# A change to a kernel

A Trainium2 kernel in raw Bass. Each change is traced through the code before it is run; then its result is given, and at the end why.

## The kernel

This version passes the check below.

~~~python
from contextlib import ExitStack
import numpy as np
import concourse.bass as bass
from concourse import mybir
F32 = mybir.dt.float32
BF16 = mybir.dt.bfloat16
ALU = mybir.AluOpType
ACT = mybir.ActivationFunctionType
AX = mybir.AxisListType
BN_EPS = 1e-5
OFFSET = 2.0 ** -18
PEDESTAL = OFFSET ** 2
BETA_BOUND = (1e-6 + PEDESTAL) ** 0.5
GAMMA_BOUND = PEDESTAL ** 0.5
SLOTS = 3
QUARTERS = 4
UP_LEFT, UP, UP_RIGHT, LEFT = range(4)
TAPS = 4
TAP_ROW = {UP_LEFT: 0, UP: 0, UP_RIGHT: 0, LEFT: 1}
TAP_FROM = {UP_LEFT: (0, -1), UP: (0, 0), UP_RIGHT: (1, 0), LEFT: (0, -1)}
TAP_TO = {UP_LEFT: (1, 0), UP: (0, 0), UP_RIGHT: (0, -1), LEFT: (1, 0)}
ACT_TAPS = ((UP,), (UP,), ())
PE_TAPS = ((), (), (UP, LEFT))
TAPS_UNIT = 3
FETCHES = (((0, 0), (0, 1), (0, 2)), ((1, 0), (1, 1), (1, 2)), ((2, 0), (2, 1), (2, 2), (3, 0)), ((3, 1), (3, 2)))
FETCH_FROM = 2
def conv_gdn(nc, x, par, biasrow, out, widths):
    B, C, H, W = out.shape
    QR = H // QUARTERS
    CD = C // SLOTS
    P = C + CD
    ROWS = QR + 1
    UR = 8
    UNITS = QR // UR
    N = UR * W
    BANK = 512
    G = P // TAPS
    BIAS_PARTS = 3
    CUT = QR // 2
    PIECES = [(h, s) for h in range(2) for s in range(SLOTS)]
    UNITS_ALL = B * UNITS
    BLOCKS = UNITS_ALL * SLOTS
    YS, WORKS = 9, 10
    DIAGONALS = [(s, tap) for s in range(SLOTS) for tap in PE_TAPS[s]]
    LOADS = 2 * 16
    LAST_PIECE = len(PIECES) - 1
    POOL_ON_ACT = ((0, "all"), (2, "all"), (4, "all"), (LAST_PIECE, "top"))
    POOL_ON_DVE = ((1, "all"), (3, "all"), (LAST_PIECE, "end"))
    ACT_POOLS = len(POOL_ON_ACT)
    WAKING = 6
    LAST = BLOCKS - SLOTS
    FOURTH = BLOCKS
    HALF = N // 2
    LAST_PARTS = ((LAST, 0, N), (LAST + 1, 0, N), (LAST + 2, 0, HALF), (LAST + 2, HALF, N), (FOURTH, 0, HALF), (FOURTH, HALF, N))
    assert P == 128 and N % BANK == 0
    ctx = ExitStack()
    with ctx:
        def sb(name, shape, dt=F32):
            return ctx.enter_context(nc.sbuf_tensor(name, shape, dt))
        def sem(name):
            return ctx.enter_context(nc.semaphore(name))
        ximg = sb("ximg", [P, 2, SLOTS, ROWS * W])
        y = sb("y", [P, YS, N])
        work = sb("work", [P, WORKS, N])
        sqd = sb("sqd", [C, 2, N])
        pool_out = sb("pool_out", [P, (QR - CUT + 1) * W], BF16)
        part = sb("part", [P, len(PIECES) + 1])
        taps = sb("taps", [P, 2 * SLOTS * TAPS])
        diag = sb("diag", [P, 2, len(DIAGONALS), P])
        ident = sb("ident", [P, P])
        hid = sb("hid", [P, TAPS])
        bnw = sb("bnw", [P, 6])
        own_tap = sb("own_tap", [P, TAPS])
        beta_e = sb("beta_e", [P, SLOTS])
        gam_e = sb("gam_e", [C, C])
        par_s = sb("par_s", [P, par.shape[1]])
        w1r = sb("w1r", [P, SLOTS, TAPS, G])
        bias_f = sb("bias_f", [BIAS_PARTS * 32, 2, SLOTS * P])
        bias_b = sb("bias_b", [BIAS_PARTS * 32, SLOTS * P], BF16)
        bias_p = sb("bias_p", [BIAS_PARTS * 32, SLOTS, P], BF16)
        ones = sb("ones", [BIAS_PARTS * 32, BANK], BF16)
        warm = sb("warm", [P, 1])
        at = 0
        cols = {}
        for name, n in widths:
            cols[name] = par_s[:, at:at + n]
            at += n
        w1_s = cols["w1"].rearrange("p (s r) -> p s r", s=SLOTS)
        w2_s = cols["w2"].rearrange("p (s m) -> p s m", s=SLOTS)
        bias_s, bnp, beta_s, gam_s = cols["bias"], cols["bn"], cols["beta"], cols["gamma"][0:C]
        R = w1_s.shape[2]
        fourth = sqd[:, 1]
        acc = ctx.enter_context(nc.psum_tensor("acc", [P, 2, N], F32))
        den = ctx.enter_context(nc.psum_tensor("den", [P, 2, N], F32))
        par_loaded = sem("par_loaded")
        bias_loaded = sem("bias_loaded")
        x_loaded = [sem(f"x_loaded{i}") for i in range(len(PIECES))]
        warm_set = sem("warm_set")
        warmed = sem("warmed")
        bias_zeroed = sem("bias_zeroed")
        ident_zeroed = sem("ident_zeroed")
        ident_ready = sem("ident_ready")
        own_tap_written = sem("own_tap_written")
        var_ready = sem("var_ready")
        bn_root = sem("bn_root")
        const_step = sem("const_step")
        consts_ready = sem("consts_ready")
        bias_split = sem("bias_split")
        pooled_act = sem("pooled_act")
        pooled_dve = sem("pooled_dve")
        hid_summed = sem("hid_summed")
        hid_normed = sem("hid_normed")
        hid_ready = sem("hid_ready")
        taps_summed = sem("taps_summed")
        taps_ready = sem("taps_ready")
        diag_ready = sem("diag_ready")
        based_act = sem("based_act")
        based_pe = sem("based_pe")
        tap_added = sem("tap_added")
        convolved = sem("convolved")
        squared = sem("squared")
        squared_pool = sem("squared_pool")
        d_moved = [sem(f"d_moved{i}") for i in range(2)]
        fourth_moved = sem("fourth_moved")
        summed = sem("summed")
        normed = sem("normed")
        scaled = sem("scaled")
        scaled_dve = sem("scaled_dve")
        stored = [sem(f"stored{i}") for i in range(WORKS)]
        def place(n):
            t, s = divmod(n, SLOTS)
            b, u = divmod(t, UNITS)
            return b, u, s
        def act_taps(n):
            return (UP,) if n < SLOTS or n >= LAST else ACT_TAPS[n % SLOTS]
        def pe_taps(n):
            return () if n < SLOTS or n >= LAST else PE_TAPS[n % SLOTS]
        def dve_taps(n):
            return [tap for tap in (UP_LEFT, LEFT, UP_RIGHT) if tap not in pe_taps(n)]
        def based(n):
            return sum(bool(act_taps(k)) for k in range(n + 1))
        def based_on_pe(n):
            return sum(bool(pe_taps(k)) for k in range(n + 1))
        def dve_adds(n):
            return sum(len(dve_taps(k)) - 1 for k in range(n + 1))
        def sums_pools(t):
            return t % UNITS < TAPS_UNIT and t // UNITS < B - 1
        def on_pool(n):
            t, s = divmod(n, SLOTS)
            return n < LAST and (s == 0 or s == 1 and sums_pools(t))
        def squares(n):
            return sum(on_pool(k) == on_pool(n) for k in range(n + 1))
        def sums(n):
            return acc[:, n % 2]
        def d_count(t):
            return (t // 2 + 1) * 16 * SLOTS
        def img(b):
            return ximg[:, b % 2]
        def in_rows(ap):
            return ap.rearrange("p (r c) -> p r c", c=W)
        def tap_in(n, tap):
            b, u, s = place(n)
            at = (TAP_ROW[tap] + u * UR) * W
            lo, hi = TAP_FROM[tap]
            return in_rows(img(b)[:, s, at:at + N])[:, :, lo:W + hi]
        def tap_to(ap, tap):
            lo, hi = TAP_TO[tap]
            return in_rows(ap)[:, :, lo:W + hi]
        def tap_w(b, s, tap):
            at = ((b % 2) * SLOTS + s) * TAPS + tap
            return taps[:, at:at + 1]
        def result(n):
            return y[:, n % YS]
        def held(n):
            return work[:, n % WORKS]
        def last_result(n):
            return fourth if n == FOURTH else result(n)[0:C]
        def last_den(n):
            return sums(LAST + 1)[0:C] if n == FOURTH else den[0:C, n % 2]
        def hid_in(n):
            return den[:, n % 2, 0:1]
        def taps_in(n):
            return den[:, n % 2, BANK:BANK + SLOTS * TAPS]
        def piece_rows(h):
            return (0, CUT) if h == 0 else (CUT, ROWS)
        def at(t, s):
            return t * SLOTS + s
        def hid_place(t):
            return at(t - 1, 0)
        def load_rows(sp, b, s, top, end):
            i = PIECES.index((int(top >= CUT), s))
            rows = x[b, s, P * W * top:P * W * end].rearrange("(p f) -> p f", p=P)
            sp.dma_start(img(b)[:, s, top * W:end * W], rows).then_inc(x_loaded[i], 16)
        def load_piece(sp, b, i):
            h, s = PIECES[i]
            r0, r1 = piece_rows(h)
            load_rows(sp, b, s, r0, r0 + UR)
            load_rows(sp, b, s, r0 + UR, r1)
        def load_second(sp, i):
            if i >= SLOTS:
                sp.wait_ge(convolved, 2 * (i - SLOTS) + 2)
            sp.wait_ge(x_loaded[i], LOADS)
            load_piece(sp, 1, i)
        def load_next(sp, b, u, s):
            last_user = (b * UNITS + u) * SLOTS + s
            sp.wait_ge(convolved, 2 * last_user + 2)
            sp.wait_ge(x_loaded[PIECES.index((u // 2, s))], LOADS * (b + 2))
            load_rows(sp, b + 2, s, u * UR, (u + 1) * UR if u < UNITS - 1 else ROWS)
        def fetches(t):
            b, k = divmod(t - FETCH_FROM, UNITS)
            return [(b, u, s) for u, s in FETCHES[k]] if 0 <= b < B - 2 else []
        def store(sp, n):
            if not 0 <= n < LAST:
                return
            b, u, s = place(n)
            sp.wait_ge(scaled, n + 1)
            r = s * QR + u * UR
            sp.dma_start(out[b, :, r:r + UR, :].rearrange("c r w -> c (r w)"), held(n)[0:C]).then_inc(stored[n % WORKS], 16)
            r = SLOTS * QR + u * UR
            sp.dma_start(out[b, s * CD:(s + 1) * CD, r:r + UR, :].rearrange("c r w -> c (r w)"),
                         held(n)[C:P]).then_inc(stored[n % WORKS], 16)
        def move_fourth(sp, n):
            s = n - LAST
            sp.wait_ge(convolved, 2 * n + 2)
            sp.wait_ge(summed, LAST - SLOTS)
            sp.dma_start(fourth[s * CD:(s + 1) * CD], result(n)[C:P]).then_inc(fourth_moved, 16)
        def store_last(sp, k):
            n, lo, hi = LAST_PARTS[k]
            r = (n - LAST) * QR + (UNITS - 1) * UR
            sp.wait_ge(scaled_dve, k + 1)
            sp.dma_start(out[B - 1, :, r + lo // W:r + hi // W, :].rearrange("c r w -> c (r w)"),
                         held(n)[0:C, lo:hi]).then_inc(stored[n % WORKS], 16)
        def stores(n):
            return 2 if n < LAST else sum(n == m for m, _, _ in LAST_PARTS)
        def wait_stored(engine, n):
            if n >= WORKS:
                engine.wait_ge(stored[n % WORKS], 32 * (n // WORKS))
        def wait_squared(engine, n):
            engine.wait_ge(squared_pool if on_pool(n) else squared, squares(n))
        def first_rows(i, part_of):
            r0, r1 = piece_rows(PIECES[i][0])
            r0, mid = max(r0, 1), (r0 + r1) // 2
            return {"all": (r0, r1), "top": (r0, mid), "end": (mid, r1)}[part_of]
        def pool_on_act(act, b, i, part_of, k):
            r0, r1 = first_rows(i, part_of)
            act.wait_ge(x_loaded[i], LOADS * (b + 1))
            if k > 0:
                act.wait_ge(pooled_act, k)
            src = img(b)[:, PIECES[i][1], r0 * W:r1 * W]
            nc.scalar.activation(pool_out[:, 0:(r1 - r0) * W], src, ACT.Copy,
                                 accum_out=part[:, i:i + 1]).then_inc(pooled_act, 1)
        def pool_next(act, t, k):
            b, u = divmod(t, UNITS)
            if b < B - 1 and u < TAPS_UNIT:
                i = 2 * u + k
                pool_on_act(act, b + 1, i, "all", ACT_POOLS + b * len(PIECES) + 2 * u + (1 - k))
        def pools_done(b):
            return ACT_POOLS + b * len(PIECES)
        def hidden(act, b, n):
            act.wait_ge(hid_summed, b + 1)
            nc.scalar.activation(bnw[:, 5:6], hid_in(n), ACT.Identity, bias=bnw[:, 1:2], scale=bnw[:, 0:1]).then_inc(hid_normed, 1)
            act.wait_ge(hid_normed, b + 1)
            nc.scalar.activation(hid[:, :], own_tap[:, :], ACT.Relu, scale=bnw[:, 5:6]).then_inc(hid_ready, 1)
        def read_taps(act, b, n):
            act.wait_ge(taps_summed, b + 1)
            half = SLOTS * TAPS
            nc.scalar.copy(taps[:, (b % 2) * half:(b % 2 + 1) * half], taps_in(n)).then_inc(taps_ready, 1)
            act.wait_ge(taps_ready, b + 1)
        def diagonals(act, b):
            for k, (s, tap) in enumerate(DIAGONALS):
                nc.scalar.activation(diag[:, b % 2, k], ident[:, :], ACT.Copy, scale=tap_w(b, s, tap)).then_inc(diag_ready, 1)
        def base_on_act(act, n):
            if n >= BLOCKS or not act_taps(n):
                return
            b, u, s = place(n)
            if n >= 2:
                act.wait_ge(convolved, 2 * (n - 2) + 2)
            nc.scalar.activation(in_rows(sums(n)), tap_in(n, UP), ACT.Identity,
                                 bias=bias_s[:, s:s + 1], scale=tap_w(b, s, UP)).then_inc(based_act, 1)
        def square(act, n):
            if not 0 <= n < LAST or on_pool(n):
                return
            act.wait_ge(convolved, 2 * n + 2)
            wait_stored(act, n)
            nc.scalar.activation(held(n), result(n), ACT.Square).then_inc(squared, 1)
        def move_d(act, n):
            if not 0 <= n < LAST:
                return
            t, s = divmod(n, SLOTS)
            wait_squared(act, n)
            if t >= 2:
                act.wait_ge(summed, (t - 2) * SLOTS + SLOTS)
            act.dma_start(sqd[s * CD:(s + 1) * CD, t % 2], held(n)[C:P]).then_inc(d_moved[t % 2], 16)
        def square_last(act, k):
            n, lo, hi = LAST_PARTS[k]
            if n == FOURTH:
                act.wait_ge(fourth_moved, 16 * SLOTS)
            else:
                act.wait_ge(convolved, 2 * n + 2)
            wait_stored(act, n)
            nc.scalar.activation(held(n)[0:C, lo:hi], last_result(n)[:, lo:hi], ACT.Square).then_inc(squared, 1)
        def rsqrt(act, n):
            if not 0 <= n < LAST:
                return
            act.wait_ge(summed, n + 1)
            s = n % SLOTS
            nc.scalar.activation(held(n), den[:, n % 2], ACT.Abs_reciprocal_sqrt, bias=beta_e[:, s:s + 1]).then_inc(normed, 1)
        def rsqrt_last(act, k):
            n, lo, hi = LAST_PARTS[k]
            act.wait_ge(summed, LAST + k + 1)
            nc.scalar.activation(held(n)[0:C, lo:hi], last_den(n)[:, lo:hi], ACT.Abs_reciprocal_sqrt,
                                 bias=beta_e[0:C, 0:1]).then_inc(normed, 1)
        def hidden_sum(n, s, col, first, last):
            return nc.tensor.matmul(hid_in(n), w1r[:, s].rearrange("p t g -> p (t g)"), col, start=first, stop=last)
        def keep_awake(n):
            for _ in range(WAKING):
                nc.tensor.matmul(den[:, n % 2, 0:BANK], bias_p[:, 0], ones[:, :], start=True, stop=True)
        def first_hidden_sums(pe):
            end = len(PIECES)
            order = ((0, pooled_act, 1), (2, pooled_act, 2), (1, pooled_dve, 1), (4, pooled_act, 3),
                     (3, pooled_dve, 2), (LAST_PIECE, pooled_act, 4), (end, pooled_dve, 3))
            for k, (i, pooled, count) in enumerate(order):
                pe.wait_ge(pooled, count)
                ins = hidden_sum(1, PIECES[min(i, LAST_PIECE)][1], part[:, i:i + 1], k == 0, k == len(order) - 1)
                if k == 2:
                    keep_awake(0)
            ins.then_inc(hid_summed, 1)
        def hidden_sums(pe, b, n):
            pe.wait_ge(pooled_act, pools_done(b))
            pe.wait_ge(normed, n - 1)
            for i, (_, s) in enumerate(PIECES):
                ins = hidden_sum(n, s, part[:, i:i + 1], i == 0, i == LAST_PIECE)
            ins.then_inc(hid_summed, 1)
        def tap_sums(pe, b, n):
            pe.wait_ge(hid_ready, b + 1)
            for s in range(SLOTS):
                ins = nc.tensor.matmul(taps_in(n)[:, s * TAPS:(s + 1) * TAPS], w2_s[:, s], hid[:, :], start=True, stop=True)
            ins.then_inc(taps_summed, 1)
        def base_on_pe(pe, n):
            if n >= BLOCKS or not pe_taps(n):
                return
            b, u, s = place(n)
            added = list(pe_taps(n))
            pe.wait_ge(diag_ready, (b + 1) * len(DIAGONALS))
            if act_taps(n):
                pe.wait_ge(based_act, based(n))
            elif n >= 2:
                pe.wait_ge(convolved, 2 * (n - 2) + 2)
            rows = BANK // W
            for j in range(N // BANK):
                dst = sums(n)[:, j * BANK:(j + 1) * BANK]
                if not act_taps(n):
                    nc.tensor.matmul(dst, bias_p[:, s], ones[:, :], start=True, stop=False)
                for tap in added:
                    ins = nc.tensor.matmul(tap_to(dst, tap), diag[:, b % 2, DIAGONALS.index((s, tap))],
                                           tap_in(n, tap)[:, j * rows:(j + 1) * rows], start=False, stop=tap == added[-1])
            ins.then_inc(based_pe, 1)
        def denominators(pe, n):
            if not 0 <= n < LAST:
                return
            t, s = divmod(n, SLOTS)
            wait_squared(pe, n)
            pe.wait_ge(d_moved[t % 2], d_count(t))
            if n >= 2:
                pe.wait_ge(normed, n - 1)
            if n == 1:
                pe.wait_ge(taps_ready, 1)
            for j in range(0, N, BANK):
                for g in range(SLOTS):
                    own = slice(g * CD, (g + 1) * CD)
                    nc.tensor.matmul(den[own, n % 2, j:j + BANK], gam_e[:, own], held(n)[0:C, j:j + BANK], start=True, stop=True)
                ins = nc.tensor.matmul(den[C:P, n % 2, j:j + BANK], gam_e[:, s * CD:(s + 1) * CD],
                                       sqd[:, t % 2, j:j + BANK], start=True, stop=True)
            ins.then_inc(summed, 1)
        def denominators_last(pe, k):
            n, lo, hi = LAST_PARTS[k]
            pe.wait_ge(squared, squares(LAST - 1) + k + 1)
            if n == FOURTH:
                pe.wait_ge(convolved, 2 * (LAST + 1) + 2)
            elif lo == 0:
                pe.wait_ge(normed, n - 1)
            for j in range(lo, hi, BANK):
                ins = nc.tensor.matmul(last_den(n)[:, j:j + BANK], gam_e[:, :], held(n)[0:C, j:j + BANK], start=True, stop=True)
            ins.then_inc(summed, 1)
        def pool_on_dve(dve, i, part_of):
            r0, r1 = first_rows(i, part_of)
            col = len(PIECES) if part_of == "end" else i
            dve.wait_ge(x_loaded[i], LOADS)
            nc.vector.reduce_sum(part[:, col:col + 1], img(0)[:, PIECES[i][1], r0 * W:r1 * W], AX.X).then_inc(pooled_dve, 1)
        def add_tap(n, tap, src, dst):
            b, u, s = place(n)
            return nc.vector.scalar_tensor_tensor(out=tap_to(dst, tap), in0=tap_in(n, tap), scalar=tap_w(b, s, tap),
                                                  in1=tap_to(src, tap), op0=ALU.mult, op1=ALU.add)
        def conv(dve, n):
            b, u, s = place(n)
            *first, last = dve_taps(n)
            if pe_taps(n):
                dve.wait_ge(based_pe, based_on_pe(n))
            else:
                dve.wait_ge(based_act, based(n))
            if (u, s) == (0, 0):
                dve.wait_ge(taps_ready, b + 1)
            for k, tap in enumerate(first):
                add_tap(n, tap, sums(n), sums(n)).then_inc(tap_added, 1)
                dve.wait_ge(tap_added, dve_adds(n) - len(first) + k + 1)
            if n >= YS:
                dve.wait_ge(scaled, n - YS + 1)
            add_tap(n, last, sums(n), result(n)).then_inc(convolved, 1)
            edge = slice(W - 1, W) if last == UP_RIGHT else slice(0, 1)
            nc.vector.tensor_copy(in_rows(result(n))[:, :, edge], in_rows(sums(n))[:, :, edge]).then_inc(convolved, 1)
        def scale_last(dve, k):
            n, lo, hi = LAST_PARTS[k]
            dve.wait_ge(normed, LAST + k + 1)
            part_of = held(n)[0:C, lo:hi]
            nc.vector.tensor_tensor(part_of, last_result(n)[:, lo:hi], part_of, ALU.mult).then_inc(scaled_dve, 1)
        def square_on_pool(pool, n):
            if not 0 <= n < LAST or not on_pool(n):
                return
            pool.wait_ge(convolved, 2 * n + 2)
            wait_stored(pool, n)
            nc.gpsimd.tensor_tensor(held(n), result(n), result(n), ALU.mult).then_inc(squared_pool, 1)
        def scale(pool, n):
            if not 0 <= n < LAST:
                return
            pool.wait_ge(normed, n + 1)
            nc.gpsimd.tensor_tensor(held(n), result(n), held(n), ALU.mult).then_inc(scaled, 1)
        block = ctx.enter_context(nc.Block())
        @block.sync
        def _(sp):
            for i in range(len(PIECES)):
                load_piece(sp, 0, i)
            for i in range(len(PIECES)):
                load_second(sp, i)
            for t in range(UNITS_ALL - 1):
                for b, u, s in fetches(t):
                    load_next(sp, b, u, s)
                store(sp, at(t - 2, 1))
                store(sp, at(t - 2, 2))
                store(sp, at(t - 1, 0))
            store(sp, LAST - 5)
            move_fourth(sp, LAST)
            store(sp, LAST - 4)
            move_fourth(sp, LAST + 1)
            move_fourth(sp, LAST + 2)
            for n in range(LAST - 3, LAST):
                store(sp, n)
            for k in range(len(LAST_PARTS)):
                store_last(sp, k)
            for k in range(WORKS):
                sp.wait_ge(stored[k], 16 * sum(stores(n) for n in range(k, FOURTH + 1, WORKS)))
        @block.scalar
        def _(act):
            act.dma_start(par_s[:, :], par[:, :]).then_inc(par_loaded, 16)
            act.wait_ge(bias_zeroed, 1)
            for i in range(BIAS_PARTS):
                act.dma_start(bias_f[32 * i:32 * i + 1, 0], biasrow[:, :]).then_inc(bias_loaded, 16)
            act.wait_ge(warm_set, 1)
            nc.scalar.activation(warm[:, :], warm[:, :], ACT.Abs_reciprocal_sqrt).then_inc(warmed, 1)
            act.wait_ge(var_ready, 1)
            nc.scalar.activation(bnw[:, 3:4], bnw[:, 2:3], ACT.Abs_reciprocal_sqrt).then_inc(bn_root, 1)
            for k, (i, part_of) in enumerate(POOL_ON_ACT):
                pool_on_act(act, 0, i, part_of, k)
            act.wait_ge(own_tap_written, TAPS + 1)
            act.wait_ge(consts_ready, 1)
            hidden(act, 0, 1)
            act.wait_ge(ident_ready, 1)
            read_taps(act, 0, 1)
            base_on_act(act, 0)
            base_on_act(act, 1)
            diagonals(act, 0)
            base_on_act(act, 2)
            for t in range(UNITS_ALL - 1):
                b, u = divmod(t, UNITS)
                chain = u == TAPS_UNIT and b < B - 1
                move_d(act, at(t - 1, 2))
                rsqrt(act, at(t - 2, 2))
                pool_next(act, t, 1)
                if chain:
                    hidden(act, b + 1, hid_place(t))
                square(act, at(t, 1))
                pool_next(act, t, 0)
                if chain:
                    read_taps(act, b + 1, hid_place(t))
                    diagonals(act, b + 1)
                base_on_act(act, at(t + 1, 0))
                rsqrt(act, at(t - 1, 0))
                move_d(act, at(t, 0))
                square(act, at(t, 2))
                rsqrt(act, at(t - 1, 1))
                move_d(act, at(t, 1))
                if t == UNITS_ALL - 2:
                    move_d(act, LAST - 1)
                base_on_act(act, at(t + 1, 1))
            rsqrt(act, LAST - SLOTS - 1)
            base_on_act(act, LAST + 2)
            square_last(act, 0)
            rsqrt(act, LAST - 3)
            square_last(act, 1)
            rsqrt(act, LAST - 2)
            rsqrt(act, LAST - 1)
            square_last(act, 2)
            square_last(act, 3)
            rsqrt_last(act, 0)
            rsqrt_last(act, 1)
            square_last(act, 4)
            square_last(act, 5)
            for k in range(2, len(LAST_PARTS)):
                rsqrt_last(act, k)
        @block.tensor
        def _(pe):
            pe.wait_ge(consts_ready, 1)
            pe.wait_ge(bias_split, 1)
            first_hidden_sums(pe)
            tap_sums(pe, 0, 1)
            for t in range(UNITS_ALL):
                b, u = divmod(t, UNITS)
                chain = u == TAPS_UNIT and b < B - 1
                for s in range(SLOTS):
                    denominators(pe, at(t - 2, s))
                if chain:
                    hidden_sums(pe, b + 1, hid_place(t))
                base_on_pe(pe, at(t, 2))
                if chain:
                    tap_sums(pe, b + 1, hid_place(t))
                    pe.wait_ge(taps_ready, b + 2)
            pe.wait_ge(normed, LAST - SLOTS - 1)
            keep_awake(LAST - SLOTS)
            for n in range(LAST - SLOTS, LAST):
                denominators(pe, n)
            for k in range(len(LAST_PARTS)):
                denominators_last(pe, k)
        @block.vector
        def _(dve):
            nc.vector.memset(warm[:, :], 1.0).then_inc(warm_set, 1)
            nc.vector.memset(w1r[:, :], 0.0)
            nc.vector.memset(ones[:, :], 1.0)
            nc.vector.memset(bias_f[:, :], 0.0).then_inc(bias_zeroed, 1)
            dve.wait_ge(par_loaded, 16)
            nc.vector.tensor_scalar(bnw[:, 2:3], bnp[:, 3:4], BN_EPS, None, ALU.add).then_inc(var_ready, 1)
            step = [0]
            def chained(ins):
                step[0] += 1
                ins.then_inc(const_step, 1)
                dve.wait_ge(const_step, step[0])
            chained(nc.vector.tensor_scalar(gam_s, gam_s, GAMMA_BOUND, None, ALU.max))
            chained(nc.vector.tensor_tensor(gam_e[:, :], gam_s, gam_s, ALU.mult))
            chained(nc.vector.tensor_scalar(gam_e[:, :], gam_e[:, :], PEDESTAL, None, ALU.subtract))
            chained(nc.vector.tensor_scalar(beta_s, beta_s, BETA_BOUND, None, ALU.max))
            chained(nc.vector.tensor_tensor(beta_e[:, :], beta_s, beta_s, ALU.mult))
            chained(nc.vector.tensor_scalar(beta_e[:, :], beta_e[:, :], PEDESTAL, None, ALU.subtract))
            for t in range(TAPS):
                chained(nc.vector.tensor_copy(w1r[:, :, t, 0:R], w1_s))
            dve.wait_ge(bn_root, 1)
            v, r, q = bnw[:, 2:3], bnw[:, 3:4], bnw[:, 4:5]
            for _ in range(2):
                chained(nc.vector.tensor_tensor(q, r, r, ALU.mult))
                chained(nc.vector.tensor_tensor(q, q, v, ALU.mult))
                chained(nc.vector.tensor_scalar(q, q, -0.5, 1.5, ALU.mult, ALU.add))
                chained(nc.vector.tensor_tensor(r, r, q, ALU.mult))
            chained(nc.vector.tensor_tensor(r, r, bnp[:, 0:1], ALU.mult))
            chained(nc.vector.tensor_tensor(q, r, bnp[:, 2:3], ALU.mult))
            chained(nc.vector.tensor_tensor(bnw[:, 1:2], bnp[:, 1:2], q, ALU.subtract))
            nc.vector.tensor_scalar(bnw[:, 0:1], r, 1.0 / (H * W), None, ALU.mult).then_inc(consts_ready, 1)
            dve.wait_ge(bias_loaded, 16 * BIAS_PARTS)
            b_at, rest, part_b = bias_f[:, 0], bias_f[:, 1], bias_b[:, :]
            for i in range(BIAS_PARTS):
                chained(nc.vector.tensor_copy(part_b, b_at))
                row = slice(32 * i, 32 * i + 32)
                ins = nc.vector.tensor_copy(bias_p[row].rearrange("p s m -> p (s m)"), bias_b[row])
                if i < BIAS_PARTS - 1:
                    chained(ins)
                    chained(nc.vector.tensor_tensor(rest, b_at, part_b, ALU.subtract))
                    chained(nc.vector.tensor_copy(b_at, rest))
            ins.then_inc(bias_split, 1)
            for i, part_of in POOL_ON_DVE:
                pool_on_dve(dve, i, part_of)
            for n in range(BLOCKS):
                conv(dve, n)
            for k in range(len(LAST_PARTS)):
                scale_last(dve, k)
        @block.gpsimd
        def _(pool):
            nc.gpsimd.memset(ident[:, :], 0.0).then_inc(ident_zeroed, 1)
            nc.gpsimd.memset(own_tap[:, :], 0.0).then_inc(own_tap_written, 1)
            for t in range(TAPS):
                pool.wait_ge(own_tap_written, t + 1)
                nc.gpsimd.memset(own_tap[t * G:(t + 1) * G, t:t + 1], 1.0).then_inc(own_tap_written, 1)
            pool.wait_ge(own_tap_written, TAPS + 1)
            pool.wait_ge(ident_zeroed, 1)
            nc.gpsimd.affine_select(out=ident[:, :], in_=ident[:, :], compare_op=ALU.not_equal, fill=1.0, base=0,
                                    pattern=[[-1, P]], channel_multiplier=1).then_inc(ident_ready, 1)
            for t in range(-1, UNITS_ALL):
                square_on_pool(pool, at(t + 1, 0))
                scale(pool, at(t - 1, 1))
                square_on_pool(pool, at(t + 1, 1))
                scale(pool, at(t - 1, 2))
                scale(pool, at(t, 0))
def kernel(x, L0_conv_w1, L0_conv_gamma, L0_conv_beta, L0_conv_running_mean, L0_conv_running_var, L0_conv_w2,
           L0_conv_b2, L0_conv_bias, L1_conv_beta, L1_conv_gamma):
    import concourse.bacc as bacc
    from concourse.bass_utils import run_bass_kernel_spmd
    w1t, w2, gammat = np.asarray(L0_conv_w1).T, np.asarray(L0_conv_w2), np.asarray(L1_conv_gamma).T
    C, R = w1t.shape
    CD, G, taps = C // SLOTS, 128 // TAPS, w2.reshape(C, -1, R)
    def by_slots(a):
        return np.stack([np.concatenate([a, a[s * CD:(s + 1) * CD]]) for s in range(SLOTS)], 1)
    w2_rows = np.zeros((TAPS, G, C), np.float32)
    w2_rows[:, :R] = taps[:, :TAPS].transpose(1, 2, 0)
    w2_rows[:, R] = np.asarray(L0_conv_b2).reshape(C, -1)[:, :TAPS].T
    bn = np.zeros((TAPS, G, 4), np.float32)
    for i, a in enumerate((L0_conv_gamma, L0_conv_beta, L0_conv_running_mean, L0_conv_running_var)):
        bn[:, :R, i] = np.asarray(a)
    bn[:, R, 1] = 1.0
    bias = by_slots(np.asarray(L0_conv_bias).reshape(-1, 1))
    fields = {
        "w1": by_slots(w1t).reshape(128, -1),
        "w2": by_slots(w2_rows.reshape(128, C).T).transpose(2, 1, 0).reshape(128, -1),
        "bias": bias.reshape(128, SLOTS),
        "bn": bn.reshape(128, 4),
        "beta": by_slots(np.asarray(L1_conv_beta).reshape(-1, 1)).reshape(128, SLOTS),
        "gamma": np.pad(gammat, ((0, CD), (0, 0))),
    }
    rows = np.pad(np.asarray(x), ((0, 0), (0, 0), (1, 0), (0, 0)))
    B, _, H, W = x.shape
    QR, UR = H // QUARTERS, 8
    slots = [np.concatenate([rows[:, :, s * QR:s * QR + QR + 1], rows[:, s * CD:(s + 1) * CD, SLOTS * QR:]], 1)
             for s in range(SLOTS)]
    chunks = [np.stack([a[:, :, r:r + UR + (r + UR == QR)].reshape(B, -1) for a in slots], 1) for r in range(0, QR, UR)]
    arrays = {
        "x": np.ascontiguousarray(np.concatenate(chunks, 2)),
        "par": np.ascontiguousarray(np.concatenate(list(fields.values()), 1)),
        "biasrow": np.ascontiguousarray(bias.reshape(128, SLOTS).T.reshape(1, -1)),
    }
    nc = bacc.Bacc("TRN2", target_bir_lowering=False, num_devices=1)
    aps = {n: nc.dram_tensor(f"in_{n}", a.shape, F32, kind="ExternalInput").ap() for n, a in arrays.items()}
    out = nc.dram_tensor("out_y", x.shape, F32, kind="ExternalOutput").ap()
    conv_gdn(nc, out=out, widths=[(name, a.shape[1]) for name, a in fields.items()], **aps)
    r = run_bass_kernel_spmd(nc, [{f"in_{n}": a for n, a in arrays.items()}], core_ids=[0])
    return r.results[0]["out_y"]
~~~

## The check

Each version is built for the chip and then run in the instruction-level simulator with its race detector on. The run must end, and the outputs must be finite and agree with the reference within bounds. A version can fail by a data race, a semaphore race, a deadlock, NaN or inf, wrong values, a read of memory that it has not written, or a refusal by the build. The simulator fills memory that was never written with NaN and refuses most reads of bytes that still belong to an earlier tile. The race detector takes semaphore waits and drains, with what follows from them, as order. Queue order serves between TensorE's matmuls and transposes, except in the row-tile case below; on another engine it does not order a compute instruction's write after an earlier compute instruction's read, whatever the distance. It also counts as data races, when nothing orders them, two engines on one PSUM bank and 32-partition quadrant, reads included; two matmuls from different row tiles of one tiling mode into one bank and quadrant; and two Pool instructions in which different Q7 cores both read or both write the same 16 partitions, the cores being counted from each operand's start partition. A wait on an engine's compute instruction covers its earlier compute instructions. Most reads of SBUF or PSUM bytes last written under another tensor's name are refused, padding included.

## Change 1, to the kernel above

~~~diff
--- before.py
+++ after.py
@@ -44,8 +44,8 @@
     DIAGONALS = [(s, tap) for s in range(SLOTS) for tap in PE_TAPS[s]]
     LOADS = 2 * 16
     LAST_PIECE = len(PIECES) - 1
-    POOL_ON_ACT = ((0, "all"), (2, "all"), (4, "all"), (LAST_PIECE, "top"))
-    POOL_ON_DVE = ((1, "all"), (3, "all"), (LAST_PIECE, "end"))
+    POOL_ON_ACT = ((0, "all", 0), (2, "all", 2), (4, "all", 4), (LAST_PIECE, "end", 6))
+    POOL_ON_DVE = ((1, "all", 1), (3, "all", 3), (LAST_PIECE, "top", 5), (LAST_PIECE, "mid", 7))
     ACT_POOLS = len(POOL_ON_ACT)
     WAKING = 6
     LAST = BLOCKS - SLOTS
@@ -64,11 +64,12 @@
         work = sb("work", [P, WORKS, N])
         sqd = sb("sqd", [C, 2, N])
         pool_out = sb("pool_out", [P, (QR - CUT + 1) * W], BF16)
-        part = sb("part", [P, len(PIECES) + 1])
+        part = sb("part", [P, len(PIECES) + 2])
         taps = sb("taps", [P, 2 * SLOTS * TAPS])
         diag = sb("diag", [P, 2, len(DIAGONALS), P])
         ident = sb("ident", [P, P])
         hid = sb("hid", [P, TAPS])
+        begun = sb("begun", [P, 1])
         bnw = sb("bnw", [P, 6])
         own_tap = sb("own_tap", [P, TAPS])
         beta_e = sb("beta_e", [P, SLOTS])
@@ -106,9 +107,15 @@
         const_step = sem("const_step")
         consts_ready = sem("consts_ready")
         bias_split = sem("bias_split")
+        x_top = sem("x_top")
+        sums_begun = sem("sums_begun")
+        first_tap_ready = sem("first_tap_ready")
+        first_tap_summed = sem("first_tap_summed")
+        half_based = sem("half_based")
         pooled_act = sem("pooled_act")
         pooled_dve = sem("pooled_dve")
         hid_summed = sem("hid_summed")
+        hid_begun = sem("hid_begun")
         hid_normed = sem("hid_normed")
         hid_ready = sem("hid_ready")
         taps_summed = sem("taps_summed")
@@ -179,6 +186,10 @@
             return sums(LAST + 1)[0:C] if n == FOURTH else den[0:C, n % 2]
         def hid_in(n):
             return den[:, n % 2, 0:1]
+        def last_hid_in(n):
+            return den[:, n % 2, 1:2]
+        def first_taps_in(n):
+            return den[:, n % 2, TAPS:2 * TAPS]
         def taps_in(n):
             return den[:, n % 2, BANK:BANK + SLOTS * TAPS]
         def piece_rows(h):
@@ -187,10 +198,13 @@
             return t * SLOTS + s
         def hid_place(t):
             return at(t - 1, 0)
+        def loaded(i, b):
+            return LOADS * (b + 1) - (LOADS // 2 if i == LAST_PIECE else 0)
         def load_rows(sp, b, s, top, end):
             i = PIECES.index((int(top >= CUT), s))
+            landed = x_top if (b, i, top) == (0, LAST_PIECE, CUT) else x_loaded[i]
             rows = x[b, s, P * W * top:P * W * end].rearrange("(p f) -> p f", p=P)
-            sp.dma_start(img(b)[:, s, top * W:end * W], rows).then_inc(x_loaded[i], 16)
+            sp.dma_start(img(b)[:, s, top * W:end * W], rows).then_inc(landed, 16)
         def load_piece(sp, b, i):
             h, s = PIECES[i]
             r0, r1 = piece_rows(h)
@@ -199,12 +213,13 @@
         def load_second(sp, i):
             if i >= SLOTS:
                 sp.wait_ge(convolved, 2 * (i - SLOTS) + 2)
-            sp.wait_ge(x_loaded[i], LOADS)
+            sp.wait_ge(x_loaded[i], loaded(i, 0))
             load_piece(sp, 1, i)
         def load_next(sp, b, u, s):
             last_user = (b * UNITS + u) * SLOTS + s
             sp.wait_ge(convolved, 2 * last_user + 2)
-            sp.wait_ge(x_loaded[PIECES.index((u // 2, s))], LOADS * (b + 2))
+            i = PIECES.index((u // 2, s))
+            sp.wait_ge(x_loaded[i], loaded(i, b + 1))
             load_rows(sp, b + 2, s, u * UR, (u + 1) * UR if u < UNITS - 1 else ROWS)
         def fetches(t):
             b, k = divmod(t - FETCH_FROM, UNITS)
@@ -239,21 +254,21 @@
             engine.wait_ge(squared_pool if on_pool(n) else squared, squares(n))
         def first_rows(i, part_of):
             r0, r1 = piece_rows(PIECES[i][0])
-            r0, mid = max(r0, 1), (r0 + r1) // 2
-            return {"all": (r0, r1), "top": (r0, mid), "end": (mid, r1)}[part_of]
-        def pool_on_act(act, b, i, part_of, k):
+            mid, end = r0 + UR, r1 - UR // 2
+            return {"all": (max(r0, 1), r1), "top": (r0, mid), "mid": (mid, end), "end": (end, r1)}[part_of]
+        def pool_on_act(act, b, i, part_of, col, k):
             r0, r1 = first_rows(i, part_of)
-            act.wait_ge(x_loaded[i], LOADS * (b + 1))
+            act.wait_ge(x_loaded[i], loaded(i, b))
             if k > 0:
                 act.wait_ge(pooled_act, k)
             src = img(b)[:, PIECES[i][1], r0 * W:r1 * W]
             nc.scalar.activation(pool_out[:, 0:(r1 - r0) * W], src, ACT.Copy,
-                                 accum_out=part[:, i:i + 1]).then_inc(pooled_act, 1)
+                                 accum_out=part[:, col:col + 1]).then_inc(pooled_act, 1)
         def pool_next(act, t, k):
             b, u = divmod(t, UNITS)
             if b < B - 1 and u < TAPS_UNIT:
                 i = 2 * u + k
-                pool_on_act(act, b + 1, i, "all", ACT_POOLS + b * len(PIECES) + 2 * u + (1 - k))
+                pool_on_act(act, b + 1, i, "all", i, ACT_POOLS + b * len(PIECES) + 2 * u + (1 - k))
         def pools_done(b):
             return ACT_POOLS + b * len(PIECES)
         def hidden(act, b, n):
@@ -266,6 +281,14 @@
             half = SLOTS * TAPS
             nc.scalar.copy(taps[:, (b % 2) * half:(b % 2 + 1) * half], taps_in(n)).then_inc(taps_ready, 1)
             act.wait_ge(taps_ready, b + 1)
+        def read_other_taps(act):
+            act.wait_ge(taps_summed, 1)
+            nc.scalar.copy(taps[:, TAPS:SLOTS * TAPS], taps_in(1)[:, TAPS:SLOTS * TAPS]).then_inc(taps_ready, 1)
+            act.wait_ge(taps_ready, 1)
+        def first_base_on_act(act):
+            act.wait_ge(first_tap_ready, 1)
+            nc.scalar.activation(sums(0)[:, 0:HALF], img(0)[:, 0, 0:HALF], ACT.Identity,
+                                 bias=bias_s[:, 0:1], scale=tap_w(0, 0, UP)).then_inc(based_act, 1)
         def diagonals(act, b):
             for k, (s, tap) in enumerate(DIAGONALS):
                 nc.scalar.activation(diag[:, b % 2, k], ident[:, :], ACT.Copy, scale=tap_w(b, s, tap)).then_inc(diag_ready, 1)
@@ -310,26 +333,36 @@
             act.wait_ge(summed, LAST + k + 1)
             nc.scalar.activation(held(n)[0:C, lo:hi], last_den(n)[:, lo:hi], ACT.Abs_reciprocal_sqrt,
                                  bias=beta_e[0:C, 0:1]).then_inc(normed, 1)
-        def hidden_sum(n, s, col, first, last):
-            return nc.tensor.matmul(hid_in(n), w1r[:, s].rearrange("p t g -> p (t g)"), col, start=first, stop=last)
+        def hidden_sum(to, s, col, first, last):
+            return nc.tensor.matmul(to, w1r[:, s].rearrange("p t g -> p (t g)"), col, start=first, stop=last)
         def keep_awake(n):
             for _ in range(WAKING):
                 nc.tensor.matmul(den[:, n % 2, 0:BANK], bias_p[:, 0], ones[:, :], start=True, stop=True)
         def first_hidden_sums(pe):
-            end = len(PIECES)
-            order = ((0, pooled_act, 1), (2, pooled_act, 2), (1, pooled_dve, 1), (4, pooled_act, 3),
-                     (3, pooled_dve, 2), (LAST_PIECE, pooled_act, 4), (end, pooled_dve, 3))
-            for k, (i, pooled, count) in enumerate(order):
+            rest = ((0, pooled_act, 1), (2, pooled_act, 2), (1, pooled_dve, 1), (3, pooled_dve, 2), (4, pooled_act, 3),
+                    (LAST_PIECE, pooled_dve, 3))
+            for k, (i, pooled, count) in enumerate(rest):
                 pe.wait_ge(pooled, count)
-                ins = hidden_sum(1, PIECES[min(i, LAST_PIECE)][1], part[:, i:i + 1], k == 0, k == len(order) - 1)
+                ins = hidden_sum(hid_in(1), PIECES[i][1], part[:, i:i + 1], k == 0, k == len(rest) - 1)
                 if k == 2:
                     keep_awake(0)
-            ins.then_inc(hid_summed, 1)
+            ins.then_inc(sums_begun, 1)
+            s = PIECES[LAST_PIECE][1]
+            pe.wait_ge(pooled_act, ACT_POOLS)
+            hidden_sum(last_hid_in(1), s, part[:, 6:7], True, False)
+            pe.wait_ge(pooled_dve, len(POOL_ON_DVE))
+            hidden_sum(last_hid_in(1), s, part[:, 7:8], False, True).then_inc(hid_summed, 1)
+        def first_tap_sums(pe):
+            pe.wait_ge(hid_ready, 1)
+            nc.tensor.matmul(first_taps_in(1), w2_s[:, 0], hid[:, :], start=True, stop=True).then_inc(first_tap_summed, 1)
+            for s in range(1, SLOTS):
+                ins = nc.tensor.matmul(taps_in(1)[:, s * TAPS:(s + 1) * TAPS], w2_s[:, s], hid[:, :], start=True, stop=True)
+            ins.then_inc(taps_summed, 1)
         def hidden_sums(pe, b, n):
             pe.wait_ge(pooled_act, pools_done(b))
             pe.wait_ge(normed, n - 1)
             for i, (_, s) in enumerate(PIECES):
-                ins = hidden_sum(n, s, part[:, i:i + 1], i == 0, i == LAST_PIECE)
+                ins = hidden_sum(hid_in(n), s, part[:, i:i + 1], i == 0, i == LAST_PIECE)
             ins.then_inc(hid_summed, 1)
         def tap_sums(pe, b, n):
             pe.wait_ge(hid_ready, b + 1)
@@ -382,11 +415,32 @@
             for j in range(lo, hi, BANK):
                 ins = nc.tensor.matmul(last_den(n)[:, j:j + BANK], gam_e[:, :], held(n)[0:C, j:j + BANK], start=True, stop=True)
             ins.then_inc(summed, 1)
-        def pool_on_dve(dve, i, part_of):
+        def pool_on_dve(dve, i, part_of, col):
             r0, r1 = first_rows(i, part_of)
-            col = len(PIECES) if part_of == "end" else i
-            dve.wait_ge(x_loaded[i], LOADS)
+            if part_of == "top":
+                dve.wait_ge(x_top, 16)
+            else:
+                dve.wait_ge(x_loaded[i], loaded(i, 0))
             nc.vector.reduce_sum(part[:, col:col + 1], img(0)[:, PIECES[i][1], r0 * W:r1 * W], AX.X).then_inc(pooled_dve, 1)
+        def begin_first_hidden(dve):
+            dve.wait_ge(consts_ready, 1)
+            dve.wait_ge(sums_begun, 1)
+            nc.vector.tensor_scalar(begun[:, :], hid_in(1), bnw[:, 0:1], bnw[:, 1:2], ALU.mult, ALU.add).then_inc(hid_begun, 1)
+        def first_hidden(dve):
+            dve.wait_ge(hid_summed, 1)
+            dve.wait_ge(hid_begun, 1)
+            nc.vector.scalar_tensor_tensor(out=bnw[:, 5:6], in0=last_hid_in(1), scalar=bnw[:, 0:1], in1=begun[:, :],
+                                           op0=ALU.mult, op1=ALU.add).then_inc(hid_normed, 1)
+            dve.wait_ge(own_tap_written, TAPS + 1)
+            dve.wait_ge(hid_normed, 1)
+            nc.vector.tensor_scalar(hid[:, :], own_tap[:, :], bnw[:, 5:6], 0.0, ALU.mult, ALU.max).then_inc(hid_ready, 1)
+        def first_base(dve):
+            dve.wait_ge(first_tap_summed, 1)
+            nc.vector.tensor_copy(taps[:, 0:TAPS], first_taps_in(1)).then_inc(first_tap_ready, 1)
+            dve.wait_ge(first_tap_ready, 1)
+            low = slice(HALF, N)
+            nc.vector.tensor_scalar(sums(0)[:, low], img(0)[:, 0, 0:N][:, low], tap_w(0, 0, UP), bias_s[:, 0:1],
+                                    ALU.mult, ALU.add).then_inc(half_based, 1)
         def add_tap(n, tap, src, dst):
             b, u, s = place(n)
             return nc.vector.scalar_tensor_tensor(out=tap_to(dst, tap), in0=tap_in(n, tap), scalar=tap_w(b, s, tap),
@@ -398,7 +452,9 @@
                 dve.wait_ge(based_pe, based_on_pe(n))
             else:
                 dve.wait_ge(based_act, based(n))
-            if (u, s) == (0, 0):
+            if n == 0:
+                dve.wait_ge(half_based, 1)
+            if n == 1 or b > 0 and (u, s) == (0, 0):
                 dve.wait_ge(taps_ready, b + 1)
             for k, tap in enumerate(first):
                 add_tap(n, tap, sums(n), sums(n)).then_inc(tap_added, 1)
@@ -458,14 +514,13 @@
             nc.scalar.activation(warm[:, :], warm[:, :], ACT.Abs_reciprocal_sqrt).then_inc(warmed, 1)
             act.wait_ge(var_ready, 1)
             nc.scalar.activation(bnw[:, 3:4], bnw[:, 2:3], ACT.Abs_reciprocal_sqrt).then_inc(bn_root, 1)
-            for k, (i, part_of) in enumerate(POOL_ON_ACT):
-                pool_on_act(act, 0, i, part_of, k)
+            for k, (i, part_of, col) in enumerate(POOL_ON_ACT):
+                pool_on_act(act, 0, i, part_of, col, k)
             act.wait_ge(own_tap_written, TAPS + 1)
             act.wait_ge(consts_ready, 1)
-            hidden(act, 0, 1)
             act.wait_ge(ident_ready, 1)
-            read_taps(act, 0, 1)
-            base_on_act(act, 0)
+            first_base_on_act(act)
+            read_other_taps(act)
             base_on_act(act, 1)
             diagonals(act, 0)
             base_on_act(act, 2)
@@ -511,7 +566,7 @@
             pe.wait_ge(consts_ready, 1)
             pe.wait_ge(bias_split, 1)
             first_hidden_sums(pe)
-            tap_sums(pe, 0, 1)
+            first_tap_sums(pe)
             for t in range(UNITS_ALL):
                 b, u = divmod(t, UNITS)
                 chain = u == TAPS_UNIT and b < B - 1
@@ -572,8 +627,12 @@
                     chained(nc.vector.tensor_tensor(rest, b_at, part_b, ALU.subtract))
                     chained(nc.vector.tensor_copy(b_at, rest))
             ins.then_inc(bias_split, 1)
-            for i, part_of in POOL_ON_DVE:
-                pool_on_dve(dve, i, part_of)
+            for i, part_of, col in POOL_ON_DVE:
+                if part_of == "mid":
+                    begin_first_hidden(dve)
+                pool_on_dve(dve, i, part_of, col)
+            first_hidden(dve)
+            first_base(dve)
             for n in range(BLOCKS):
                 conv(dve, n)
             for k in range(len(LAST_PARTS)):
~~~

### Trace

1. Hunks in order.
- `POOL_ON_ACT` and `POOL_ON_DVE` gain a column; piece 5 is split into top (DVE, column 5), mid (DVE, column 7) and end (ACT, column 6). `ACT_POOLS` stays 4.
- `part` gets 8 columns; new `begun` [P,1].
- New semaphores `x_top`, `sums_begun`, `first_tap_ready`, `first_tap_summed`, `half_based`, `hid_begun`.
- `last_hid_in(1)` is `den[:, 1, 1:2]`; `first_taps_in(1)` is `den[:, 1, 4:8]`.
- `loaded(i, b)` subtracts 16 for piece 5; its first image-0 DMA increments `x_top`.
- `load_second`, `load_next`, `pool_on_act`, `pool_on_dve` wait on `loaded`; `first_rows` has new cuts.
- `read_other_taps`, `first_base_on_act` on ACT.
- `first_hidden_sums` becomes two groups; `first_tap_sums` is new.
- `begin_first_hidden`, `first_hidden`, `first_base` on DVE.
- `conv` waits on `half_based` at n=0 and `taps_ready` at n=1.
- The ACT, PE and DVE blocks call these.

2. Shapes. P = C + C/3 = 128 gives C = 96. `FETCHES` and `u // 2` imply UNITS = 4, so QR = 32, CUT = 16, ROWS = 33. `acc` and `den` are [P, 2, N] fp32 and share 16 KiB per partition, and N is a multiple of 512. The value of W is not printed. N = 512 would put `taps_in` (`BANK:BANK + 12`) out of range, so N = 1024, W = 128, HALF = 512. Each half of `den` and `acc` is two banks. `hid_in(1)`, `last_hid_in(1)` and `first_taps_in(1)` are columns 0, 1 and 4..7 of one bank, the first of `den[:, 1]`, on all 128 partitions. `taps_in(1)` is the second bank.

3. Load counts. Piece 5 of image 0 is `load_rows(.., 16, 24)` into `x_top` and `load_rows(.., 24, 33)` into `x_loaded[5]`. So `x_loaded[5]` is 16 after image 0, 48 after image 1, 80 after image 2; `loaded(5, b)` gives 16, 48, 80. Can `x_loaded[5] >= 16` be met by image 1? `load_second` issues those DMAs only after `sp.wait_ge(x_loaded[i], loaded(i, 0))` and `convolved >= 6`; conv of block 2 follows the DVE mid pool in program order and depends on `hid_summed`, which needs the ACT end pool. `load_next` for image 2 waits 48 before adding. The counts agree.

4. Row cover of piece 5: r0 = 16, r1 = 33, mid = 24, end = 29. Top 16..24 is exactly the `x_top` DMA; mid 24..29 and end 29..33 lie in the second DMA and wait on 16. The three ranges tile 16..33. For h = 0, "all" stays (1, 16). Convolution reads of image 0 rows 16..24 in slot 2 occur on PE at block 8, behind `pe.wait_ge(pooled_dve, 3)`, and on DVE behind its own `x_top` wait. Covered by those waits.

5. The PE queue in the new `first_hidden_sums`:
- k = 0..5 accumulate columns 0, 2, 1, 3, 4, 5 of `part` into `hid_in(1)`, with waits `pooled_act` 1, 2, 3 and `pooled_dve` 1, 2, 3. DVE counts: piece 1 gives 1, piece 3 gives 2, top gives 3. `keep_awake(0)` writes `den[:, 0, 0:512]`, another bank.
- `ins.then_inc(sums_begun, 1)`.
- `pe.wait_ge(pooled_act, ACT_POOLS)`, that is 4.
- `hidden_sum(last_hid_in(1), s, part[:, 6:7], True, False)`, the matmul called M6 here.
- `pe.wait_ge(pooled_dve, 4)`, then M7 on column 7, incrementing `hid_summed`.

M6 with start clears the written-bits of the whole bank, but the first group is finished and the Trainium skill, "PSUM — Partial Sum Buffer", states that only bits are cleared, not data. Column 0 keeps its sum, and M7 adds onto column 1.

6. The DVE queue there: top pool (`pooled_dve` 3), then `begin_first_hidden`: `dve.wait_ge(consts_ready, 1)`, `dve.wait_ge(sums_begun, 1)`, `tensor_scalar(begun, hid_in(1), ...)` reading bank column 0, then the mid pool (`pooled_dve` 4). Is this read ordered with M6, which writes column 1 of the same bank?
- DVE after M6: the read waits on `sums_begun`, which is incremented by the matmul before M6. It covers earlier matmuls only.
- M6 after the read: M6's one new wait is `pooled_act >= 4`. That increment comes from ACT's end pool, whose waits are `x_loaded[5] >= 16` and `pooled_act >= 3`. ACT's earlier waits are `bias_zeroed`, `warm_set`, `var_ready` and loads, all from before the read. PE's latest DVE wait is `pooled_dve >= 3`, the top pool, which precedes the read. PE never waits on `hid_begun`.
- M7 waits `pooled_dve >= 4`, from the mid pool after the read, so M7 is covered; M6 stands before that wait.

The same PSUM page states that two engines on one bank and quadrant collide even at disjoint columns, and the check counts such a pair as a data race. PE's M6 and DVE's read share the bank and all four quadrants with no order in either direction. This pair exists on every schedule.

7. `first_hidden`: the read of `last_hid_in(1)` waits `hid_summed >= 1`, `begun` is guarded by `hid_begun`. It forms `last * bnw0 + (hid * bnw0 + bnw1)`, equal to the old scale and bias on the total. One PSUM tensor input, fp32 pointer scalars, two SBUF scalars of one dtype: legal. `hid` is `max(own_tap * bnw5, 0)` after `own_tap_written >= 5` and `hid_normed >= 1`. `hid_summed`, `hid_normed` and `hid_ready` each get one increment for image 0, as before the change, so later `b + 1` counts hold.

8. Taps. `first_tap_sums` waits `hid_ready >= 1`, which covers both DVE reads of the bank, then writes columns 4..7. DVE copies them after `first_tap_summed`, while PE writes slots 1 and 2 into the second bank, which ACT reads after `taps_summed >= 1`. Distinct banks. `taps[:, 0:4]` is written by DVE and `taps[:, 4:12]` by ACT; `diagonals` uses slot 2 after `taps_ready >= 1`. `denominators(pe, 1)` overwrites both banks after `taps_ready >= 1` and `squared_pool`, which follows `convolved` and so the DVE copy.

9. Block 0 base. ACT writes `sums(0)[:, 0:512]`, DVE writes `[512:1024]`: separate banks. The UP tap is offset 0 with no column shift, matching `img(0)[:, 0, 0:N]`. Piece 0 is known to ACT through its pool; DVE reaches it through `sums_begun`. `conv(0)` waits `based_act >= 1` and `half_based >= 1`. `based_act` still counts one for block 0. `conv(1)` waits `taps_ready >= 1` for slot 1's weights.

10. Cycles. `sums_begun` needs `pooled_dve >= 3`, given before DVE waits; `pooled_dve >= 4` needs only `sums_begun` and a load. ACT's `first_tap_ready` wait follows its fourth pool. No cycle forms. The declared SBUF sizes grow by 8 bytes per partition.

11. Weighing. Counts, values and the later bank uses close on quoted waits. The one open item is step 6: M6 writes `den[:, 1, 1:2]` while DVE may read `den[:, 1, 0:1]` in the same bank, early in the run and ahead of anything else that could fail. The forecast is a data race reported as a PSUM bank conflict between TensorE and VectorE.

Verdict before the run: it fails with a data race (chance of passing: 6 in 100).

### Result

The version failed with a data race.

~~~text
PsumBankConflict: PSUM bank conflict (core 0): DVE READ(den) and the earlier PE WRITE(den) both use PSUM bank 6, partitions 0-31, and nothing orders them: the earlier instruction is PE instruction #13 and engine DVE is only synchronized with PE instructions through #12.
Prior Instruction I-833 :  PE Matmult wait:S[pooled_act]>=4 out=[dt.float32@den_set+1025:[[2048, 128], [1, 1]]] in=[dt.float32@part_set+6:[[8, 128], [1, 1]], dt.float32@w1r_set+256:[[384, 128], [1, 128]]] start_tensor_calc=True stop_tensor_calc=False tile_size=(128, 128) tile_position=(0, 0) 
Current Instruction I-1591 : DVE TensorScalarPtr wait:S[sums_begun]>=1 out=[dt.float32@begun_set:[[1, 128], [1, 1]]] in=[dt.float32@den_set+1024:[[2048, 128], [1, 1]], dt.float32@bnw_set:[[6, 128], [1, 1]], dt.float32@bnw_set+1:[[6, 128], [1, 1]]] op0=AluOpType.mult reverse0=False op1=AluOpType.add reverse1=False apply_transpose=False is_tensor_scalar_addr=False is_scalar_tensor_tensor=False is_tensor_tensor_scan=False negate_second_output=False  update:S[hid_begun]++1
~~~

## Trying a fix

Step 6 found this: I-833 on PE, `pooled_act>=4`, writes column 1 (`den_set+1025`); DVE's I-1591, `sums_begun>=1`, reads column 0 (`den_set+1024`), both in bank 6. DVE knows PE only through #12. A `hid_begun` wait before that matmul supplies the missing order and keeps the early read.

~~~diff
--- before.py
+++ after.py
@@ -350,4 +350,5 @@
             s = PIECES[LAST_PIECE][1]
             pe.wait_ge(pooled_act, ACT_POOLS)
+            pe.wait_ge(hid_begun, 1)
             hidden_sum(last_hid_in(1), s, part[:, 6:7], True, False)
             pe.wait_ge(pooled_dve, len(POOL_ON_DVE))
~~~

`hid_begun` rises on completion of the DVE read, so the column 6 matmul now follows it, and the column 7 matmul comes later still. No cycle forms: that read needs only `consts_ready` and `sums_begun`, both given before PE's new wait. Later PE writes to bank 6 follow `hid_ready`, then the first conv. No count or space changes. The remaining risk is a fault elsewhere in the large change that the early stop hid. Chance of passing: 90 in 100.

The patched version passed the check.

The pass confirms that the `hid_begun` wait cures the fault in the simulator; the patched version was not run on a chip. The patch keeps the split and the early DVE read, but gives up any overlap of that read with the column 6 matmul. Moving PE's wait on `pooled_dve` above that matmul would also order it, at the price of holding it behind the mid pool.

## Why change 1 failed

The Trainium skill, "PSUM — Partial Sum Buffer", gives the rule: two engines that access one bank and quadrant at the same time collide even at disjoint columns, so PSUM is to be guarded by bank and quadrant, not by address. The kernel before the change had no read between these matmuls; its only read of `hid_in` for image 0 waited on `hid_summed`, after the last one.

On a chip the result would be at risk when the two overlap in time: that page reports a collision error and mostly wrong data for the reader.

The trace in hindsight. The forecast was right, and step 6 decided it. Step 4 has one slip: it places PE's reads of rows 16..24 at block 8 only, but `TAP_ROW[LEFT]` is 1, so the LEFT tap of block 5 already reads row 16. The same `pooled_dve` wait covers that read, so the step's conclusion stands. Step 2 inferred N = 1024 without W being printed; the message's start offset for `hid_in(1)` and its row step agree with it. The failing run stopped at this conflict. The patched version leaves the places of `last_hid_in` and `first_taps_in` as they were and passed, which bears out step 8's claim about columns 4..7 and the closures of steps 7, 9 and 10. The trace named no second fault, and none showed.

To carry over. When a change splits a PSUM accumulation so that another engine reads the first part early, find the bank and the quadrants of that read and of each matmul issued after the signalling one. Where both are shared, even at different columns, the two need an order in one direction or the other, or a different bank or quadrant.
